# A change to a kernel

A Trainium2 kernel in raw Bass. Each change is traced through the code before it is run; then its result is given, and at the end why.

## The inputs

From the reference program:

~~~python
kernel_name = 'mk_recurrent_d1_jaxref_r8_f4af7a'
~~~

The reference program's inputs, by name, type and shape:

~~~text
L0_attn_x: float32 [4, 256, 512]
L0_attn_wq: float32 [512, 4096]
L0_attn_wk: float32 [512, 1024]
L0_attn_wv: float32 [512, 1024]
L0_attn_wo: float32 [4096, 512]
L0_ffn_w1: int32 [5504, 64]
L0_ffn_s1: float32 [11008]
L0_ffn_w2: int32 [5504, 64]
L0_ffn_s2: float32 [11008]
L0_ffn_w3: int32 [5504, 64]
L0_ffn_s3: float32 [11008]
~~~

## The kernel

This version passes the check below. Parts that the changes do not touch are left out, as marked.

~~~python
from contextlib import ExitStack
import numpy as np
import concourse.bass as bass
from concourse import mybir
B, SEQ, D = 4, 256, 512
HD, NQ, NKV = 128, 32, 8
GH = NQ // NKV
HALF = HD // 2
F = 1376
GROUP = 64
P = 128
TOK = B * SEQ
NT = TOK // P
DT = D // P
IT = 512
FT = -(-F // P)
FR = F - (FT - 1) * P
PK = D // 2
R2 = F * D // 2 // GROUP // P
EPS = 1e-5
SM = float(HD) ** -0.5
NEG = -3.0e38
TOP = 3.0e38
RING = 5
CHUNKS = 6 + GH
ALL_W = CHUNKS * NKV
ALL_Y = NT * NKV
C_COS, C_SIN, C_MASK, C_ID, C_W = 0, SEQ, 2 * SEQ, 2 * SEQ + 3 * P, 2 * SEQ + 4 * P
def build(nc, x, wq, wk, wv, wo, w1, s1, w2, s2, w3, s3, const, out):
    f32, f32r, i32 = mybir.dt.float32, mybir.dt.float32r, mybir.dt.int32
    ALU, ACT = mybir.AluOpType, mybir.ActivationFunctionType
# ... lines 32 to 41 left out
    with ctx:
        def sb(name, shape, dt, at=ctx):
            return at.enter_context(nc.sbuf_tensor(name, shape, dt))
        def sem(name):
            return ctx.enter_context(nc.semaphore(name))
        gate = sb("gate", [P, NT, D], f32)
        cst = sb("cst", [P, C_W], f32)
        cos, sin = cst[:, C_COS:C_COS + SEQ], cst[:, C_SIN:C_SIN + SEQ]
        mask, ident = cst[:, C_MASK:C_MASK + 3 * P], cst[:, C_ID:C_ID + P]
        raw = sb("raw", [P, RING, D], f32)
        xh = sb("xh", [P, DT, TOK], f32r)
        xl = sb("xl", [P, DT, TOK], f32r)
        main = ctx.enter_context(ExitStack())
# ... lines 55 to 87 left out
        q = sb("q", [P, GH, IT], f32, main)
        qh = sb("qh", [P, GH, 2, P], f32r, main)
        ql = sb("ql", [P, GH, 2, P], f32r, main)
        probs = sb("probs", [P, 2 * GH, 3 * P], f32, main)
        vh = sb("vh", [P, 2, IT // P, HD], f32r, main)
        vl = sb("vl", [P, 2, IT // P, HD], f32r, main)
        pace = sb("pace", [P, 2 * GH], f32, main)
        nmx = sb("nmx", [P, 2 * GH, 2], f32, main)
        rsum = sb("rsum", [P, 2 * GH, 2], f32, main)
        rinv = sb("rinv", [P, 2 * GH, 2], f32, main)
        ph = sb("ph", [P, 3, GH * P], f32r, main)
        pl = sb("pl", [P, 3, GH * P], f32r, main)
# ... lines 100 to 104 left out
        bank = [ctx.enter_context(nc.psum_tensor(f"bank{i}", [P, 512], f32)) for i in range(8)]
        S_B, PJ_B, T_B, O_B = bank[0:2], bank[2:4], bank[4:6], bank[6:8]
        X_B = (2, 3, 4, 5, 4, 5, 6, 7)
# ... lines 108 to 119 left out
        ab_ps, silu_done, h_done, hh_done, hl_done = (
            sem("ab_ps"), sem("silu_done"), sem("h_done"), sem("hh_done"), sem("hl_done"))
        ffn_ps, ffn_read, gate_done = sem("ffn_ps"), sem("ffn_read"), sem("gate_done")
        scores_ps, masked, exp_done, rinv_done, probs_done = (
            sem("scores_ps"), sem("masked"), sem("exp_done"), sem("rinv_done"), sem("probs_done"))
        proj_ps, cos_done, swapped, sin_done, rope_done = (
            sem("proj_ps"), sem("cos_done"), sem("swapped"), sem("sin_done"), sem("rope_done"))
        khq_done, klq_done = sem("khq_done"), sem("klq_done")
        vT_done, v_ps, vh_done, vl_done = sem("vT_done"), sem("v_ps"), sem("vh_done"), sem("vl_done")
        pT_ps, ph_done, pl_done = sem("pT_ps"), sem("ph_done"), sem("pl_done")
        o_ps, oh_done, ol_done = sem("o_ps"), sem("oh_done"), sem("ol_done")
        y_ps, acc_done = sem("y_ps"), sem("acc_done")
        wh_done, wl_done = sem("wh_done"), sem("wl_done")
        rest_mul, rest_done = sem("rest_mul"), sem("rest_done")
        final, last_final = sem("final"), sem("last_final")
        def wait(eng, s, value):
            if isinstance(value, int) and value <= 0:
                return
            eng.wait_ge(s, value)
        def cnt(per, g, bp, c):
            return 2 * per * g + (per * bp + c)
        def second(ap):
            return ap.rearrange("p (b t n) -> p b t n", b=2, t=2)[:, :, 1, :]
        def spread(ap, *sizes):
            return ap.to_broadcast(list(sizes))
        block = ctx.enter_context(nc.Block())
        def wo_chunk(g, h):
            return CHUNKS * g + (6 + h)
        def in_chunk(g, c):
            return CHUNKS * g + c
        @block.sync
        def _(sp):
            def load_x(i):
                sp.dma_start(xn[:, i, :], x_v[:, i, :]).then_inc(x_in[i], 16)
# ... lines 154 to 156 left out
            def load13(t):
                rows = P if t < FT - 1 else FR
                wait(sp, nib_done, t - 1)
                for m in range(2):
                    sp.dma_start(packed[0:rows, t % 2, m, :], w13_v[m][t * P:t * P + rows, :]) \
                        .then_inc(w13_in[t % 2], 16)
# ... lines 163 to 182 left out
            def load_in(w, g, c):
                src = (wk_v, wv_v)[c][:, :, bass.ds(g * HD, HD)] if c < 2 else \
                    wq_v[:, :, bass.ds(g * (GH * HD) + (c - 2) * HD, HD)]
                s = w if isinstance(w, int) else c + CHUNKS
                sp.dma_start(raw[:, s % RING, :].rearrange("p (t n) -> p t n", t=DT), src) \
                    .then_inc(raw_in[s % RING], 16)
# ... lines 189 to 219 left out
        def _(pool):
# ... lines 221 to 225 left out
            def hid_lo(t, s):
                for half in range(2):
                    pool.wait_ge(hh_done, 2 * t + (half + 1))
                    cols = slice(half * IT, half * IT + IT)
                    nc.gpsimd.tensor_tensor(hl[:, s, cols], act_h[:, half, :], hh[:, s, cols].bitcast(f32),
                                            ALU.subtract).then_inc(hl_done, 1)
# ... lines 232 to 243 left out
            def w_lo(w, slot, hi, lo):
                pool.wait_ge(wh_done, w + 1)
                nc.gpsimd.tensor_tensor(lo, raw[:, slot, :], hi.bitcast(f32), ALU.subtract).then_inc(wl_done, 1)
            def flat(ap):
                return ap.rearrange("p t n -> p (t n)")
            def lo_in(g, c):
                w_lo(in_chunk(g, c), c % RING, flat(wih[:, c]), flat(wil[:, c]))
            def lo_wo(g, h):
                w_lo(wo_chunk(g, h), (6 + h) % RING, woh[:, h, :], wol[:, h, :])
            def sin_part(g, bp, c):
                s = (5 * bp + c) % 2
                pool.wait_ge(swapped, cnt(5, g, bp, c + 1))
                v = swap[:, s, :].rearrange("p (b n) -> p b n", b=2)
                nc.gpsimd.tensor_tensor(v, v, spread(sin.unsqueeze(1), P, 2, SEQ), ALU.mult).then_inc(sin_done, 1)
                pool.wait_ge(sin_done, cnt(5, g, bp, c + 1))
                pool.wait_ge(cos_done, cnt(5, g, bp, c + 1))
                dst = q[:, c - 1, :] if c else k[:, bp, :]
                nc.gpsimd.tensor_tensor(dst, dst, swap[:, s, :], ALU.add).then_inc(rope_done, 1)
            pool.wait_ge(ab_ps, 4 * FT)
            for c in range(6):
                lo_in(0, c)
            hid_lo(10, 0)
            for c in range(5):
                sin_part(0, 0, c)
            def rest(t):
                pool.wait_ge(acc_done, 8 * (NKV - 2) + t + 1)
                pool.wait_ge(gate_done, NT)
                nc.gpsimd.tensor_tensor(acc[:, t, :], acc[:, t, :], gate[:, t, :], ALU.mult).then_inc(rest_mul, 1)
                w = ALL_W + t
                pool.wait_ge(rest_mul, t + 1)
                pool.wait_ge(raw_in[w % RING], 16 * (w // RING + 1))
                nc.gpsimd.tensor_tensor(acc[:, t, :], acc[:, t, :], raw[:, w % RING, :], ALU.add) \
                    .then_inc(rest_done, 1)
            def add_rest(t):
                pool.wait_ge(acc_done, 8 * (NKV - 1) + t + 1)
                nc.gpsimd.tensor_tensor(gate[:, t, :], gate[:, t, :], acc[:, t, :], ALU.add).then_inc(final, 1)
            def step(g, bp, last):
                ng, nbp = (g, 1) if bp == 0 else (g + 1, 0)
                more = not (last and bp == 1)
                w = bp == 0
                nxt = w and not last
                if not more:
                    for t in range(4, NT):
                        rest(t)
                        add_rest(t - 4)
                    for t in range(4, NT - 1):
                        add_rest(t)
                    return
                if more:
                    sin_part(ng, nbp, 0)
                if w:
                    lo_wo(g, 0)
                    lo_wo(g, 1)
                    lo_wo(g, 2)
                    lo_wo(g, 3)
                for c in range(1, 5):
                    sin_part(ng, nbp, c)
                if w and last:
                    for t in range(4):
                        rest(t)
                if nxt:
                    for c in range(6):
                        lo_in(g + 1, c)
            def group(g, last=False):
                step(g, 0, last)
                step(g, 1, last)
# ... lines 310 to 314 left out
        def _(act):
            def root(part):
                act.wait_ge(ln_small, 6 * part + 1)
                cols = slice(4 * part, 4 * part + 4)
                nc.scalar.activation(std[:, 1, cols], std[:, 0, cols], ACT.Sqrt).then_inc(std_done, 1)
            def x_hi(tiles):
                for i in tiles:
                    act.wait_ge(xT_ps, i + 1)
                    nc.scalar.activation(xh[:, :, i * P:(i + 1) * P],
                                         bank[X_B[i]][:, :].rearrange("p (t n) -> p t n", t=DT),
                                         ACT.Copy).then_inc(xh_done, 1)
            def w13_hi(t, s):
                for m in range(2):
                    act.wait_ge(W13_ps, 2 * t + (m + 1))
                    wait(act, ab_ps, 4 * t - 4)
                    nc.scalar.activation(W13h[:, s, m].rearrange("p t n -> p (t n)"), bank[m][:, :],
                                         ACT.Copy).then_inc(W13h_done, 1)
            def silu(t, half):
                act.wait_ge(ab_ps, 4 * t + (2 * half + 1))
                wait(act, hl_done, 2 * t + (half - 1))
                nc.scalar.activation(act_h[:, half, :], bank[2 + 2 * half][:, :], ACT.Silu).then_inc(silu_done, 1)
            def hid_hi(t, u, s, half):
                act.wait_ge(h_done, 2 * t + (half + 1))
                wait(act, ffn_read, 8 * u)
                nc.scalar.activation(hh[:, s, half * IT:half * IT + IT],
                                     act_h[:, half, :], ACT.Copy).then_inc(hh_done, 1)
# ... lines 341 to 383 left out
            def w_hi(slot, use, hi):
                act.wait_ge(raw_in[slot], 16 * use)
                nc.scalar.activation(hi, raw[:, slot, :], ACT.Copy).then_inc(wh_done, 1)
            def hi_in(g, c):
                wait(act, proj_ps, cnt(6, g, -1, c + 1))
                w_hi(c % RING, 2 * g + (c // RING + 1), wih[:, c].rearrange("p t n -> p (t n)"))
            def hi_wo(g, h):
                wait(act, y_ps, 8 * g)
                w_hi((6 + h) % RING, 2 * g + ((6 + h) // RING + 1), woh[:, h, :])
            def halves(g, bp, c):
                a = 5 * bp + c
                act.wait_ge(proj_ps, cnt(6, g, bp, (c + 2 if c else 1)))
                wait(act, rope_done, cnt(5, g, bp, c - 1))
                src = PJ_B[(c + 1 if c else 0) % 2]
                nc.scalar.activation(swap[0:HALF, a % 2, :], src[HALF:P, :], ACT.Copy)
                nc.scalar.activation(swap[HALF:P, a % 2, :], src[0:HALF, :], ACT.Copy).then_inc(swapped, 1)
            def kq_hi(g, bp, c):
                act.wait_ge(rope_done, cnt(5, g, bp, c + 1))
                if c:
                    nc.scalar.activation(qh[:, c - 1], second(q[:, c - 1]), ACT.Copy).then_inc(khq_done, 1)
                else:
                    wait(act, scores_ps, cnt(8, g, bp, -8))
                    nc.scalar.activation(kh[:, bp, :], k[:, bp, :], ACT.Copy).then_inc(khq_done, 1)
            def v_out(g, bp):
                act.wait_ge(proj_ps, cnt(6, g, bp, 2))
                wait(act, v_ps, cnt(1, g, bp, 0))
                nc.scalar.activation(vT[:, :], PJ_B[1][:, :], ACT.Copy).then_inc(vT_done, 1)
            def v_hi(g, bp, t_bank):
                act.wait_ge(v_ps, cnt(1, g, bp, 1))
                wait(act, o_ps, cnt(4, g, bp, -4))
                nc.scalar.activation(vh[:, bp].rearrange("p t n -> p (t n)"), t_bank[:, :],
                                     ACT.Copy).then_inc(vh_done, 1)
            def exps(g, bp, b, h):
                s = 4 * b + h
                act.wait_ge(masked, cnt(8, g, bp, s + 1))
                for i, (c0, c1) in enumerate(((0, P), (P, 3 * P))):
                    e = nc.scalar.activation(probs[:, s, c0:c1], probs[:, s, c0:c1], ACT.Exp,
                                             bias=nmx[:, s, i:i + 1], scale=-1.0, accum_out=rsum[:, s, i:i + 1])
                e.then_inc(exp_done, 1)
            def weigh(g, bp, b, h):
                s = 4 * b + h
                act.wait_ge(rinv_done, cnt(8, g, bp, s + 1))
                for i, (c0, c1) in enumerate(((0, P), (P, 3 * P))):
                    m = nc.scalar.activation(probs[:, s, c0:c1], probs[:, s, c0:c1], ACT.Copy,
                                             scale=rinv[:, s, i:i + 1])
                m.then_inc(probs_done, 1)
            def p_hi(g, bp, b, r):
                j = 4 * b + r
                act.wait_ge(pT_ps, cnt(6, g, bp, 3 * b + r + 1))
                wait(act, o_ps, cnt(4, g, bp, 2 * b))
                nc.scalar.activation(ph[:, r, :], T_B[(7 * bp + j) % 2][:, :], ACT.Copy).then_inc(ph_done, 1)
            def o_hi(g, bp, j):
                act.wait_ge(o_ps, cnt(4, g, bp, j + 1))
                wait(act, y_ps, cnt(4, g, bp, j - 3))
                nc.scalar.activation(oh[:, j].rearrange("p h n -> p (h n)"), O_B[j % 2][:, :],
                                     ACT.Copy).then_inc(oh_done, 1)
            act.wait_ge(ab_ps, 4 * FT)
            for c in range(6):
# ... lines 442 to 446 left out
            for t in range(NT):
                act.wait_ge(ffn_read, 5 * NT + t + 1)
                nc.scalar.activation(gate[:, t, :], gate[:, t, :], ACT.Silu).then_inc(gate_done, 1)
            halves(0, 0, 1)
            v_hi(0, 0, T_B[1])
            kq_hi(0, 0, 0)
            for c in range(2, 5):
                halves(0, 0, c)
                kq_hi(0, 0, c - 1)
# ... lines 456 to 458 left out
            def step(g, bp, last):
# ... lines 460 to 463 left out
                if not more:
                    p_hi(g, bp, 0, 0)
                    p_hi(g, bp, 0, 1)
                    exps(g, bp, 1, 2)
                    exps(g, bp, 1, 3)
                    weigh(g, bp, 1, 1)
                    p_hi(g, bp, 0, 2)
                    weigh(g, bp, 1, 2)
                    weigh(g, bp, 1, 3)
                    o_hi(g, bp, 0)
                    o_hi(g, bp, 1)
                    for r in range(3):
                        p_hi(g, bp, 1, r)
                    o_hi(g, bp, 2)
                    o_hi(g, bp, 3)
                    return
                for r in range(3):
                    p_hi(g, bp, 0, r)
                if more:
                    halves(ng, nbp, 0)
# ... lines 484 to 494 left out
                exps(g, bp, 1, 1)
                exps(g, bp, 1, 2)
                exps(g, bp, 1, 3)
                v_hi(ng, nbp, T_B[(7 * bp + 3) % 2])
                halves(ng, nbp, 2)
                kq_hi(ng, nbp, 0)
                p_hi(g, bp, 1, 0)
                halves(ng, nbp, 3)
                p_hi(g, bp, 1, 1)
                kq_hi(ng, nbp, 1)
                p_hi(g, bp, 1, 2)
                kq_hi(ng, nbp, 2)
                halves(ng, nbp, 4)
                kq_hi(ng, nbp, 3)
                o_hi(g, bp, 2)
                o_hi(g, bp, 3)
# ... lines 511 to 514 left out
                    exps(ng, nbp, 1, 0)
                    exps(ng, nbp, 1, 1)
                if nxt:
                    for c in range(6):
                        hi_in(g + 1, c)
            def group(g, last=False):
                step(g, 0, last)
                step(g, 1, last)
# ... lines 523 to 527 left out
        def _(dve):
            def small(i, part, fn, *args):
                dve.wait_ge(ln_small, 6 * part + i)
                fn(*args).then_inc(ln_small, 1)
# ... lines 532 to 550 left out
            def norm(i):
                nc.vector.tensor_scalar(xn[:, i, :], xn[:, i, :], mv[:, i, 0:1], std[:, 1, i:i + 1],
                                        ALU.subtract, ALU.mult).then_inc(xn_done, 1)
            def x_lo(i):
                dve.wait_ge(xh_done, i + 1)
                cols = slice(i * P, (i + 1) * P)
                nc.vector.tensor_tensor(xl[:, :, cols], bank[X_B[i]][:, :].rearrange("p (t n) -> p t n", t=DT),
                                        xh[:, :, cols].bitcast(f32), ALU.subtract).then_inc(xl_done, 1)
            def dequant13(t, s, use):
# ... lines 560 to 570 left out
                GS = 2 * DT
# ... lines 572 to 581 left out
            def hid(t, half):
                dve.wait_ge(silu_done, 2 * t + (half + 1))
                dve.wait_ge(ab_ps, 4 * t + (2 * half + 2))
                nc.vector.tensor_tensor(act_h[:, half, :], act_h[:, half, :], bank[3 + 2 * half][:, :],
                                        ALU.mult).then_inc(h_done, 1)
# ... lines 587 to 664 left out
            def cos_part(g, bp, c):
                dve.wait_ge(swapped, cnt(5, g, bp, c + 1))
                if c == 0:
                    wait(dve, scores_ps, cnt(8, g, bp, -8))
                dst = q[:, c - 1, :] if c else k[:, bp, :]
                nc.vector.tensor_tensor(dst.rearrange("p (b n) -> p b n", b=2),
                                        PJ_B[(c + 1 if c else 0) % 2][:, :].rearrange("p (b n) -> p b n", b=2),
                                        spread(cos.unsqueeze(1), P, 2, SEQ), ALU.mult).then_inc(cos_done, 1)
            def kq_lo(g, bp, c):
                dve.wait_ge(khq_done, cnt(5, g, bp, c + 1))
                if c:
                    nc.vector.tensor_tensor(ql[:, c - 1], second(q[:, c - 1]), qh[:, c - 1].bitcast(f32),
                                            ALU.subtract).then_inc(klq_done, 1)
                else:
                    nc.vector.tensor_tensor(kl[:, bp, :], k[:, bp, :], kh[:, bp, :].bitcast(f32),
                                            ALU.subtract).then_inc(klq_done, 1)
            def masking(g, bp, b, h0):
                wait(dve, pT_ps, cnt(6, g, bp, 3 * b - 3))
                for h in (h0, h0 + 1):
                    s = 4 * b + h
                    dve.wait_ge(scores_ps, cnt(8, g, bp, s + 1))
                    nc.vector.memset(pace[:, s:s + 1], 0.0)
                    for i, (c0, c1) in enumerate(((0, P), (P, 3 * P))):
                        m = nc.vector.tensor_tensor_reduce(
                            out=probs[:, s, c0:c1], in0=S_B[s % 2][:, c0:c1], in1=mask[:, c0:c1], scale=-SM,
                            scalar=TOP, op0=ALU.add, op1=ALU.min, accum_out=nmx[:, s, i:i + 1])
                    m.then_inc(masked, 1)
            def inverse(g, bp, b, h):
                s = 4 * b + h
                dve.wait_ge(exp_done, cnt(8, g, bp, s + 1))
                nc.vector.reciprocal(rinv[:, s, :], rsum[:, s, :]).then_inc(rinv_done, 1)
            def normalise(g, bp, b, h):
                s = 4 * b + h
                inverse(g, bp, b, h)
                dve.wait_ge(rinv_done, cnt(8, g, bp, s + 1))
                for i, (c0, c1) in enumerate(((0, P), (P, 3 * P))):
                    m = nc.vector.tensor_scalar(probs[:, s, c0:c1], probs[:, s, c0:c1], rinv[:, s, i:i + 1], None,
                                                ALU.mult)
                m.then_inc(probs_done, 1)
            def p_lo(g, bp, b, r):
                dve.wait_ge(ph_done, cnt(6, g, bp, 3 * b + r + 1))
                nc.vector.tensor_tensor(pl[:, r, :], T_B[(7 * bp + 4 * b + r) % 2][:, :], ph[:, r, :].bitcast(f32),
                                        ALU.subtract).then_inc(pl_done, 1)
            def v_lo(g, bp, t_bank):
                dve.wait_ge(vh_done, cnt(1, g, bp, 1))
                nc.vector.tensor_tensor(vl[:, bp].rearrange("p t n -> p (t n)"), t_bank[:, :],
                                        vh[:, bp].rearrange("p t n -> p (t n)").bitcast(f32),
                                        ALU.subtract).then_inc(vl_done, 1)
            def o_lo(g, bp, j):
                dve.wait_ge(oh_done, cnt(4, g, bp, j + 1))
                nc.vector.tensor_tensor(ol[:, j].rearrange("p h n -> p (h n)"), O_B[j % 2][:, :],
                                        oh[:, j].rearrange("p h n -> p (h n)").bitcast(f32),
                                        ALU.subtract).then_inc(ol_done, 1)
            def accumulate(g, bp, t):
                dve.wait_ge(y_ps, cnt(4, g, bp, t + 1))
# ... lines 720 to 723 left out
                else:
                    nc.vector.tensor_tensor(a, a, o, ALU.add).then_inc(acc_done, 1)
            def finish(bp, t):
                n = 4 * bp + t
                dve.wait_ge(y_ps, cnt(4, NKV - 1, bp, t + 1))
                dve.wait_ge(rest_done, n + 1)
                nc.vector.tensor_tensor(gate[:, n, :], O_B[t % 2][:, :], gate[:, n, :], ALU.mult).then_inc(acc_done, 1)
                if n == NT - 1:
                    dve.wait_ge(acc_done, ALL_Y)
                    nc.vector.tensor_tensor(gate[:, n, :], gate[:, n, :], acc[:, n, :], ALU.add) \
                        .then_inc(last_final, 1)
# ... lines 735 to 737 left out
            cos_part(0, 0, 1)
            v_lo(0, 0, T_B[1])
            kq_lo(0, 0, 0)
            for c in range(2, 5):
                cos_part(0, 0, c)
                kq_lo(0, 0, c - 1)
            kq_lo(0, 0, 4)
# ... lines 745 to 749 left out
            def step(g, bp, last):
                ng, nbp = (g, 1) if bp == 0 else (g + 1, 0)
                more = not (last and bp == 1)
                if not more:
# ... lines 754 to 758 left out
                    inverse(g, bp, 1, 2)
                    finish(0, 3)
                    inverse(g, bp, 1, 3)
                    p_lo(g, bp, 0, 2)
                    o_lo(g, bp, 0)
                    o_lo(g, bp, 1)
                    p_lo(g, bp, 1, 0)
                    p_lo(g, bp, 1, 1)
                    finish(1, 0)
                    p_lo(g, bp, 1, 2)
                    finish(1, 1)
                    o_lo(g, bp, 2)
                    o_lo(g, bp, 3)
                    finish(1, 2)
                    finish(1, 3)
                    return
                for r in range(3):
                    p_lo(g, bp, 0, r)
                if more:
                    cos_part(ng, nbp, 0)
# ... lines 779 to 785 left out
                normalise(g, bp, 1, 2)
                normalise(g, bp, 1, 3)
                if more:
                    v_lo(ng, nbp, T_B[(7 * bp + 3) % 2])
                    cos_part(ng, nbp, 2)
                    kq_lo(ng, nbp, 0)
                    p_lo(g, bp, 1, 0)
                cos_part(ng, nbp, 3)
                p_lo(g, bp, 1, 1)
                kq_lo(ng, nbp, 1)
                p_lo(g, bp, 1, 2)
                kq_lo(ng, nbp, 2)
                if more:
                    cos_part(ng, nbp, 4)
# ... lines 800 to 824 left out
            def group(g, last=False):
                step(g, 0, last)
                step(g, 1, last)
# ... lines 828 to 832 left out
        def _(pe):
            def three(out_, pairs, ahead=None):
                n = len(pairs)
                for i, (sh, sl, mh, ml) in enumerate(pairs):
                    if ahead and i in ahead:
                        ahead[i]()
                    nc.tensor.matmul(out_, sh, mh, start=(i == 0), stop=False)
                    nc.tensor.matmul(out_, sh, ml, start=False, stop=False)
                    m = nc.tensor.matmul(out_, sl, mh, start=False, stop=(i == n - 1))
                return m
# ... lines 843 to 895 left out
            def turns2(*tiles):
                return [lambda t=t: w2_turn(t) for t in tiles]
# ... lines 898 to 913 left out
            def project(g, bp, c, ahead=None):
                if bp == 0:
                    pe.wait_ge(wl_done, in_chunk(g, c) + 1)
                if c == 3:
                    wait(pe, vT_done, cnt(1, g, bp, 1))
                else:
                    r = {0: -1, 1: 0, 2: 1, 4: 2, 5: 3}[c]
                    wait(pe, cos_done, cnt(5, g, bp, r))
                cols = slice(bp * IT, bp * IT + IT)
                three(PJ_B[c % 2][:, :],
                      [(wih[:, c, d, :], wil[:, c, d, :], xh[:, d, cols], xl[:, d, cols])
                       for d in range(DT)], ahead).then_inc(proj_ps, 1)
            def v_turn(g, bp, t_bank):
                pe.wait_ge(vT_done, cnt(1, g, bp, 1))
                for t in range(IT // P):
                    i = nc.tensor.transpose(t_bank[:, t * P:(t + 1) * P], vT[:, t * P:(t + 1) * P], ident)
                i.then_inc(v_ps, 1)
            def scores(g, bp, b, h):
                s = 4 * b + h
                if b == 0:
                    pe.wait_ge(rope_done, cnt(5, g, bp, h + 2))
                wait(pe, masked, cnt(8, g, bp, s - 1))
                c = b * SEQ
                nc.tensor.matmul(S_B[s % 2][:, 0:P], q[:, h, c:c + P], k[:, bp, c:c + P], start=True, stop=True)
                if b == 0:
                    pe.wait_ge(klq_done, cnt(5, g, bp, h + 2))
                three(S_B[s % 2][:, P:3 * P], [(qh[:, h, b, :], ql[:, h, b, :], kh[:, bp, c:c + SEQ],
                                                kl[:, bp, c:c + SEQ])]).then_inc(scores_ps, 1)
            def p_turn(g, bp, b, r, last):
                j = 4 * b + r
                if r == 0:
                    pe.wait_ge(probs_done, cnt(8, g, bp, 4 * b + 4))
                if j == 5:
                    if last:
                        pe.wait_ge(pl_done, cnt(6, g, bp, 2))
                    else:
                        pe.wait_ge(vl_done, cnt(1, g, bp, 2))
                else:
                    wait(pe, pl_done, cnt(6, g, bp, {0: -1, 1: 0, 2: 1, 4: 3, 6: 4}[j]))
                    if j == 1:
                        pe.wait_ge(vl_done, cnt(1, g, bp, 1))
                for h in range(GH):
                    i = nc.tensor.transpose(T_B[(7 * bp + j) % 2][:, h * P:(h + 1) * P],
                                            probs[:, 4 * b + h, r * P:(r + 1) * P], ident)
                i.then_inc(pT_ps, 1)
            def attend(g, bp, b, late=False):
                pe.wait_ge(vl_done, cnt(1, g, bp, 1))
                for t in range(2):
                    j = 2 * b + t
                    if b == 0:
                        wait(pe, acc_done, cnt(4, g, bp, t - 1))
                    else:
                        pe.wait_ge(ol_done, cnt(4, g, bp, t + 1))
                    if late:
                        pe.wait_ge(acc_done, cnt(4, g, bp, t + 1))
                    blocks = ((0, 0),) if t == 0 else ((1, 0), (2, 1))
                    pe.wait_ge(pl_done, cnt(6, g, bp, 3 * b + (1 if t == 0 else 3)))
                    three(O_B[j % 2][:, :], [(vh[:, bp, 2 * b + kt, :], vl[:, bp, 2 * b + kt, :],
                                              ph[:, r, :], pl[:, r, :]) for r, kt in blocks]).then_inc(o_ps, 1)
            def out_project(g, bp, t, early=False):
                pe.wait_ge(ol_done, cnt(4, g, bp, t + 1 if t > 1 or early else t + 3))
                if t > 1:
                    pe.wait_ge(acc_done, cnt(4, g, bp, t - 1))
                if bp == 0 and t == 0:
                    pe.wait_ge(wl_done, wo_chunk(g, GH - 1) + 1)
                three(O_B[t % 2][:, :], [(oh[:, t, h, :], ol[:, t, h, :], woh[:, h, :], wol[:, h, :])
                                         for h in range(GH)]).then_inc(y_ps, 1)
            pe.wait_ge(h_done, 2 * FT)
            project(0, 0, 0)
# ... lines 983 to 994 left out
            def step(g, bp, last):
                begun = isinstance(g, int) and g == 0 and bp == 0
                ng, nbp = (g, 1) if bp == 0 else (g + 1, 0)
                more = not (last and bp == 1)
                if not more:
                    p_turn(g, bp, 0, 0, True)
                    p_turn(g, bp, 0, 1, True)
                    out_project(g, 0, 3)
                    p_turn(g, bp, 0, 2, True)
                    attend(g, bp, 0)
                    p_turn(g, bp, 1, 0, True)
                    p_turn(g, bp, 1, 1, True)
                    out_project(g, bp, 0, True)
                    p_turn(g, bp, 1, 2, True)
                    out_project(g, bp, 1, True)
                    attend(g, bp, 1, True)
                    out_project(g, bp, 2)
                    out_project(g, bp, 3)
                    return
                p_turn(g, bp, 0, 0, not more)
                p_turn(g, bp, 0, 1, not more)
                if not begun:
                    project(ng, nbp, 0)
                p_turn(g, bp, 0, 2, not more)
                if not begun:
                    project(ng, nbp, 1)
                attend(g, bp, 0)
                scores(g, bp, 1, 0)
                scores(g, bp, 1, 1)
                project(ng, nbp, 2)
                scores(g, bp, 1, 2)
                scores(g, bp, 1, 3)
                if more:
                    pe.wait_ge(pl_done, cnt(6, g, bp, 2))
                    v_turn(ng, nbp, T_B[(7 * bp + 3) % 2])
                    project(ng, nbp, 3)
                    project(ng, nbp, 4, {3: lambda: p_turn(g, bp, 1, 0, False)})
                p_turn(g, bp, 1, 1, False)
                project(ng, nbp, 5, {2: lambda: p_turn(g, bp, 1, 2, False)})
                attend(g, bp, 1)
                if more:
                    scores(ng, nbp, 0, 0)
                    scores(ng, nbp, 0, 1)
                out_project(g, bp, 0)
                scores(ng, nbp, 0, 2)
                scores(ng, nbp, 0, 3)
                if last:
                    out_project(g, bp, 1)
                    scores(ng, nbp, 1, 0)
                    scores(ng, nbp, 1, 1)
                    out_project(g, bp, 2)
                    scores(ng, nbp, 1, 2)
                    scores(ng, nbp, 1, 3)
                    return
                out_project(g, bp, 1)
                out_project(g, bp, 2)
                out_project(g, bp, 3)
            def group(g, last=False):
                step(g, 0, last)
                step(g, 1, last)
# ... lines 1055 to 1058 left out
def constants():
# ... lines 1060 to 1063 left out
    c[:, C_COS:C_COS + SEQ] = np.concatenate([cos, cos])
    c[:, C_SIN:C_SIN + SEQ] = np.concatenate([-sin, sin])
    i, j = np.arange(P)[:, None], np.arange(P)[None, :]
    for n, ok in enumerate((j <= i, j > i, j <= i)):
        c[:, C_MASK + n * P:C_MASK + (n + 1) * P] = np.where(ok, 0.0, NEG)
    c[:, C_ID:C_ID + P] = np.eye(P)
    return c
_INS = ["L0_attn_x", "L0_attn_wq", "L0_attn_wk", "L0_attn_wv", "L0_attn_wo",
        "L0_ffn_w1", "L0_ffn_s1", "L0_ffn_w2", "L0_ffn_s2", "L0_ffn_w3", "L0_ffn_s3"]
def kernel(**inputs):
# ... lines 1074 to 1079 left out
    for name, a in [(n, inputs[n]) for n in _INS] + [("constants", constants())]:
        a = _np.ascontiguousarray(a)
        arrays[f"in_{name}"] = a
        args.append(nc.dram_tensor(f"in_{name}", a.shape, _mybir.dt.from_np(a.dtype), kind="ExternalInput").ap())
    args.append(nc.dram_tensor("out_0", (B, SEQ, D), _mybir.dt.float32, kind="ExternalOutput").ap())
# ... lines 1085 to 1088 left out
~~~

## The check

Each version is built for the chip and then run in the instruction-level simulator with its race detector on. The run must end, and the outputs must be finite and agree with the reference within bounds. A version can fail by a data race, a semaphore race, a deadlock, NaN or inf, wrong values, a read of memory that it has not written, or a refusal by the build. The simulator fills memory that was never written with NaN and refuses most reads of bytes that still belong to an earlier tile.

## Change 1, to the kernel above

~~~diff
--- before.py
+++ after.py
@@ -25,7 +25,7 @@
 CHUNKS = 6 + GH
 ALL_W = CHUNKS * NKV
 ALL_Y = NT * NKV
-C_COS, C_SIN, C_MASK, C_ID, C_W = 0, SEQ, 2 * SEQ, 2 * SEQ + 3 * P, 2 * SEQ + 4 * P
+C_COS, C_SIN, C_MASK, C_ID, C_W = 0, SEQ, 2 * SEQ, 2 * SEQ + 4 * P, 2 * SEQ + 5 * P
 def build(nc, x, wq, wk, wv, wo, w1, s1, w2, s2, w3, s3, const, out):
     f32, f32r, i32 = mybir.dt.float32, mybir.dt.float32r, mybir.dt.int32
     ALU, ACT = mybir.AluOpType, mybir.ActivationFunctionType
@@ -47,7 +47,8 @@
         gate = sb("gate", [P, NT, D], f32)
         cst = sb("cst", [P, C_W], f32)
         cos, sin = cst[:, C_COS:C_COS + SEQ], cst[:, C_SIN:C_SIN + SEQ]
-        mask, ident = cst[:, C_MASK:C_MASK + 3 * P], cst[:, C_ID:C_ID + P]
+        causal, plain, far, keep = [cst[:, C_MASK + n * P:C_MASK + (n + 1) * P] for n in range(4)]
+        ident = cst[:, C_ID:C_ID + P]
         raw = sb("raw", [P, RING, D], f32)
         xh = sb("xh", [P, DT, TOK], f32r)
         xl = sb("xl", [P, DT, TOK], f32r)
@@ -88,10 +89,11 @@
         q = sb("q", [P, GH, IT], f32, main)
         qh = sb("qh", [P, GH, 2, P], f32r, main)
         ql = sb("ql", [P, GH, 2, P], f32r, main)
-        probs = sb("probs", [P, 2 * GH, 3 * P], f32, main)
+        probs = sb("probs", [P, 2 * GH, 2 * P], f32, main)
+        vd = sb("vd", [P, 2, HD], f32, main)
         vh = sb("vh", [P, 2, IT // P, HD], f32r, main)
         vl = sb("vl", [P, 2, IT // P, HD], f32r, main)
-        pace = sb("pace", [P, 2 * GH], f32, main)
+        pace = sb("pace", [P, 4 * GH], f32, main)
         nmx = sb("nmx", [P, 2 * GH, 2], f32, main)
         rsum = sb("rsum", [P, 2 * GH, 2], f32, main)
         rinv = sb("rinv", [P, 2 * GH, 2], f32, main)
@@ -120,12 +122,13 @@
         ab_ps, silu_done, h_done, hh_done, hl_done = (
             sem("ab_ps"), sem("silu_done"), sem("h_done"), sem("hh_done"), sem("hl_done"))
         ffn_ps, ffn_read, gate_done = sem("ffn_ps"), sem("ffn_read"), sem("gate_done")
-        scores_ps, masked, exp_done, rinv_done, probs_done = (
-            sem("scores_ps"), sem("masked"), sem("exp_done"), sem("rinv_done"), sem("probs_done"))
+        scores_ps, merged, masked, exp_done, rinv_done, probs_done = (
+            sem("scores_ps"), sem("merged"), sem("masked"), sem("exp_done"), sem("rinv_done"), sem("probs_done"))
         proj_ps, cos_done, swapped, sin_done, rope_done = (
             sem("proj_ps"), sem("cos_done"), sem("swapped"), sem("sin_done"), sem("rope_done"))
         khq_done, klq_done = sem("khq_done"), sem("klq_done")
         vT_done, v_ps, vh_done, vl_done = sem("vT_done"), sem("v_ps"), sem("vh_done"), sem("vl_done")
+        vd_copied, vd_done, vdh_done, vdl_done, kept = sem("vd_copied"), sem("vd_done"), sem("vdh_done"), sem("vdl_done"), sem("kept")
         pT_ps, ph_done, pl_done = sem("pT_ps"), sem("ph_done"), sem("pl_done")
         o_ps, oh_done, ol_done = sem("o_ps"), sem("oh_done"), sem("ol_done")
         y_ps, acc_done = sem("y_ps"), sem("acc_done")
@@ -265,6 +268,14 @@
             hid_lo(10, 0)
             for c in range(5):
                 sin_part(0, 0, c)
+            def near(g, bp, b):
+                m = spread(keep.unsqueeze(1), P, GH, P)
+                for p_, s_, out_ in ((ph, ph_done, ph), (pl, pl_done, pl)):
+                    pool.wait_ge(s_, cnt(4, g, bp, 2 * b + 2))
+                    wait(pool, o_ps, cnt(4, g, bp, 2 * b))
+                    nc.gpsimd.tensor_tensor(out_[:, 2, :].rearrange("p (h n) -> p h n", h=GH),
+                                            p_[:, 1, :].bitcast(f32).rearrange("p (h n) -> p h n", h=GH), m,
+                                            ALU.mult).then_inc(kept, 1)
             def rest(t):
                 pool.wait_ge(acc_done, 8 * (NKV - 2) + t + 1)
                 pool.wait_ge(gate_done, NT)
@@ -283,12 +294,18 @@
                 w = bp == 0
                 nxt = w and not last
                 if not more:
-                    for t in range(4, NT):
+                    near(g, bp, 0)
+                    rest(3)
+                    rest(4)
+                    near(g, bp, 1)
+                    add_rest(0)
+                    for t in range(5, NT):
                         rest(t)
                         add_rest(t - 4)
                     for t in range(4, NT - 1):
                         add_rest(t)
                     return
+                near(g, bp, 0)
                 if more:
                     sin_part(ng, nbp, 0)
                 if w:
@@ -296,13 +313,19 @@
                     lo_wo(g, 1)
                     lo_wo(g, 2)
                     lo_wo(g, 3)
-                for c in range(1, 5):
-                    sin_part(ng, nbp, c)
+                sin_part(ng, nbp, 1)
+                sin_part(ng, nbp, 2)
+                near(g, bp, 1)
+                sin_part(ng, nbp, 3)
+                if nxt:
+                    lo_in(g + 1, 0)
+                    lo_in(g + 1, 1)
+                sin_part(ng, nbp, 4)
                 if w and last:
-                    for t in range(4):
+                    for t in range(3):
                         rest(t)
                 if nxt:
-                    for c in range(6):
+                    for c in range(2, 6):
                         lo_in(g + 1, c)
             def group(g, last=False):
                 step(g, 0, last)
@@ -411,27 +434,30 @@
             def v_hi(g, bp, t_bank):
                 act.wait_ge(v_ps, cnt(1, g, bp, 1))
                 wait(act, o_ps, cnt(4, g, bp, -4))
-                nc.scalar.activation(vh[:, bp].rearrange("p t n -> p (t n)"), t_bank[:, :],
+                nc.scalar.activation(vh[:, bp, 0::2, :], t_bank[:, :].rearrange("p (t n) -> p t n", n=HD)[:, 0::2, :],
                                      ACT.Copy).then_inc(vh_done, 1)
+            def vd_hi(g, bp):
+                act.wait_ge(vd_done, cnt(1, g, bp, 1))
+                nc.scalar.activation(vh[:, bp, 1::2, :], vd[:, :, :], ACT.Copy).then_inc(vdh_done, 1)
             def exps(g, bp, b, h):
                 s = 4 * b + h
                 act.wait_ge(masked, cnt(8, g, bp, s + 1))
-                for i, (c0, c1) in enumerate(((0, P), (P, 3 * P))):
+                for i, (c0, c1) in enumerate(((0, P), (P, 2 * P))):
                     e = nc.scalar.activation(probs[:, s, c0:c1], probs[:, s, c0:c1], ACT.Exp,
                                              bias=nmx[:, s, i:i + 1], scale=-1.0, accum_out=rsum[:, s, i:i + 1])
                 e.then_inc(exp_done, 1)
             def weigh(g, bp, b, h):
                 s = 4 * b + h
                 act.wait_ge(rinv_done, cnt(8, g, bp, s + 1))
-                for i, (c0, c1) in enumerate(((0, P), (P, 3 * P))):
+                for i, (c0, c1) in enumerate(((0, P), (P, 2 * P))):
                     m = nc.scalar.activation(probs[:, s, c0:c1], probs[:, s, c0:c1], ACT.Copy,
                                              scale=rinv[:, s, i:i + 1])
                 m.then_inc(probs_done, 1)
             def p_hi(g, bp, b, r):
-                j = 4 * b + r
-                act.wait_ge(pT_ps, cnt(6, g, bp, 3 * b + r + 1))
+                j = 3 * b + r
+                act.wait_ge(pT_ps, cnt(4, g, bp, 2 * b + r + 1))
                 wait(act, o_ps, cnt(4, g, bp, 2 * b))
-                nc.scalar.activation(ph[:, r, :], T_B[(7 * bp + j) % 2][:, :], ACT.Copy).then_inc(ph_done, 1)
+                nc.scalar.activation(ph[:, r, :], T_B[(5 * bp + j) % 2][:, :], ACT.Copy).then_inc(ph_done, 1)
             def o_hi(g, bp, j):
                 act.wait_ge(o_ps, cnt(4, g, bp, j + 1))
                 wait(act, y_ps, cnt(4, g, bp, j - 3))
@@ -449,6 +475,7 @@
                 nc.scalar.activation(gate[:, t, :], gate[:, t, :], ACT.Silu).then_inc(gate_done, 1)
             halves(0, 0, 1)
             v_hi(0, 0, T_B[1])
+            vd_hi(0, 0)
             kq_hi(0, 0, 0)
             for c in range(2, 5):
                 halves(0, 0, c)
@@ -467,17 +494,16 @@
                     exps(g, bp, 1, 2)
                     exps(g, bp, 1, 3)
                     weigh(g, bp, 1, 1)
-                    p_hi(g, bp, 0, 2)
                     weigh(g, bp, 1, 2)
                     weigh(g, bp, 1, 3)
                     o_hi(g, bp, 0)
                     o_hi(g, bp, 1)
-                    for r in range(3):
+                    for r in range(2):
                         p_hi(g, bp, 1, r)
                     o_hi(g, bp, 2)
                     o_hi(g, bp, 3)
                     return
-                for r in range(3):
+                for r in range(2):
                     p_hi(g, bp, 0, r)
                 if more:
                     halves(ng, nbp, 0)
@@ -495,15 +521,18 @@
                 exps(g, bp, 1, 1)
                 exps(g, bp, 1, 2)
                 exps(g, bp, 1, 3)
-                v_hi(ng, nbp, T_B[(7 * bp + 3) % 2])
+                v_hi(ng, nbp, T_B[(5 * bp + 2) % 2])
                 halves(ng, nbp, 2)
                 kq_hi(ng, nbp, 0)
+                vd_hi(ng, nbp)
                 p_hi(g, bp, 1, 0)
+                p_hi(g, bp, 1, 1)
                 halves(ng, nbp, 3)
-                p_hi(g, bp, 1, 1)
                 kq_hi(ng, nbp, 1)
-                p_hi(g, bp, 1, 2)
                 kq_hi(ng, nbp, 2)
+                if nxt:
+                    hi_in(g + 1, 0)
+                    hi_in(g + 1, 1)
                 halves(ng, nbp, 4)
                 kq_hi(ng, nbp, 3)
                 o_hi(g, bp, 2)
@@ -515,7 +544,7 @@
                     exps(ng, nbp, 1, 0)
                     exps(ng, nbp, 1, 1)
                 if nxt:
-                    for c in range(6):
+                    for c in range(2, 6):
                         hi_in(g + 1, c)
             def group(g, last=False):
                 step(g, 0, last)
@@ -679,15 +708,19 @@
                     nc.vector.tensor_tensor(kl[:, bp, :], k[:, bp, :], kh[:, bp, :].bitcast(f32),
                                             ALU.subtract).then_inc(klq_done, 1)
             def masking(g, bp, b, h0):
-                wait(dve, pT_ps, cnt(6, g, bp, 3 * b - 3))
+                wait(dve, pT_ps, cnt(4, g, bp, 2 * b - 2))
                 for h in (h0, h0 + 1):
                     s = 4 * b + h
+                    own, both = S_B[s % 2][:, 0:P], S_B[s % 2][:, 2 * P:3 * P]
                     dve.wait_ge(scores_ps, cnt(8, g, bp, s + 1))
-                    nc.vector.memset(pace[:, s:s + 1], 0.0)
-                    for i, (c0, c1) in enumerate(((0, P), (P, 3 * P))):
+                    nc.vector.memset(pace[:, 2 * s:2 * s + 1], 0.0)
+                    nc.vector.copy_predicated(both, far.bitcast(i32), S_B[s % 2][:, P:2 * P]).then_inc(merged, 1)
+                    dve.wait_ge(merged, cnt(8, g, bp, s + 1))
+                    nc.vector.memset(pace[:, 2 * s + 1:2 * s + 2], 0.0)
+                    for i, (src, add) in enumerate(((own, causal), (both, plain))):
                         m = nc.vector.tensor_tensor_reduce(
-                            out=probs[:, s, c0:c1], in0=S_B[s % 2][:, c0:c1], in1=mask[:, c0:c1], scale=-SM,
-                            scalar=TOP, op0=ALU.add, op1=ALU.min, accum_out=nmx[:, s, i:i + 1])
+                            out=probs[:, s, i * P:(i + 1) * P], in0=src, in1=add, scale=-SM, scalar=TOP,
+                            op0=ALU.add, op1=ALU.min, accum_out=nmx[:, s, i:i + 1])
                     m.then_inc(masked, 1)
             def inverse(g, bp, b, h):
                 s = 4 * b + h
@@ -697,19 +730,28 @@
                 s = 4 * b + h
                 inverse(g, bp, b, h)
                 dve.wait_ge(rinv_done, cnt(8, g, bp, s + 1))
-                for i, (c0, c1) in enumerate(((0, P), (P, 3 * P))):
+                for i, (c0, c1) in enumerate(((0, P), (P, 2 * P))):
                     m = nc.vector.tensor_scalar(probs[:, s, c0:c1], probs[:, s, c0:c1], rinv[:, s, i:i + 1], None,
                                                 ALU.mult)
                 m.then_inc(probs_done, 1)
             def p_lo(g, bp, b, r):
-                dve.wait_ge(ph_done, cnt(6, g, bp, 3 * b + r + 1))
-                nc.vector.tensor_tensor(pl[:, r, :], T_B[(7 * bp + 4 * b + r) % 2][:, :], ph[:, r, :].bitcast(f32),
+                dve.wait_ge(ph_done, cnt(4, g, bp, 2 * b + r + 1))
+                nc.vector.tensor_tensor(pl[:, r, :], T_B[(5 * bp + 3 * b + r) % 2][:, :], ph[:, r, :].bitcast(f32),
                                         ALU.subtract).then_inc(pl_done, 1)
             def v_lo(g, bp, t_bank):
+                tiles = t_bank[:, :].rearrange("p (t n) -> p t n", n=HD)
+                wait(dve, vdl_done, cnt(1, g, bp, 0))
+                dve.wait_ge(v_ps, cnt(1, g, bp, 1))
+                nc.vector.tensor_copy(vd[:, :, :], tiles[:, 1::2, :]).then_inc(vd_copied, 1)
+                dve.wait_ge(vd_copied, cnt(1, g, bp, 1))
+                nc.vector.tensor_tensor(vd[:, :, :], vd[:, :, :], tiles[:, 0::2, :], ALU.subtract).then_inc(vd_done, 1)
                 dve.wait_ge(vh_done, cnt(1, g, bp, 1))
-                nc.vector.tensor_tensor(vl[:, bp].rearrange("p t n -> p (t n)"), t_bank[:, :],
-                                        vh[:, bp].rearrange("p t n -> p (t n)").bitcast(f32),
+                nc.vector.tensor_tensor(vl[:, bp, 0::2, :], tiles[:, 0::2, :], vh[:, bp, 0::2, :].bitcast(f32),
                                         ALU.subtract).then_inc(vl_done, 1)
+            def vd_lo(g, bp):
+                dve.wait_ge(vdh_done, cnt(1, g, bp, 1))
+                nc.vector.tensor_tensor(vl[:, bp, 1::2, :], vd[:, :, :], vh[:, bp, 1::2, :].bitcast(f32),
+                                        ALU.subtract).then_inc(vdl_done, 1)
             def o_lo(g, bp, j):
                 dve.wait_ge(oh_done, cnt(4, g, bp, j + 1))
                 nc.vector.tensor_tensor(ol[:, j].rearrange("p h n -> p (h n)"), O_B[j % 2][:, :],
@@ -738,6 +780,7 @@
             cos_part(0, 0, 1)
             v_lo(0, 0, T_B[1])
             kq_lo(0, 0, 0)
+            vd_lo(0, 0)
             for c in range(2, 5):
                 cos_part(0, 0, c)
                 kq_lo(0, 0, c - 1)
@@ -759,20 +802,18 @@
                     inverse(g, bp, 1, 2)
                     finish(0, 3)
                     inverse(g, bp, 1, 3)
-                    p_lo(g, bp, 0, 2)
                     o_lo(g, bp, 0)
                     o_lo(g, bp, 1)
                     p_lo(g, bp, 1, 0)
                     p_lo(g, bp, 1, 1)
                     finish(1, 0)
-                    p_lo(g, bp, 1, 2)
                     finish(1, 1)
                     o_lo(g, bp, 2)
                     o_lo(g, bp, 3)
                     finish(1, 2)
                     finish(1, 3)
                     return
-                for r in range(3):
+                for r in range(2):
                     p_lo(g, bp, 0, r)
                 if more:
                     cos_part(ng, nbp, 0)
@@ -786,14 +827,14 @@
                 normalise(g, bp, 1, 2)
                 normalise(g, bp, 1, 3)
                 if more:
-                    v_lo(ng, nbp, T_B[(7 * bp + 3) % 2])
+                    v_lo(ng, nbp, T_B[(5 * bp + 2) % 2])
                     cos_part(ng, nbp, 2)
                     kq_lo(ng, nbp, 0)
                     p_lo(g, bp, 1, 0)
+                    p_lo(g, bp, 1, 1)
+                    vd_lo(ng, nbp)
                 cos_part(ng, nbp, 3)
-                p_lo(g, bp, 1, 1)
                 kq_lo(ng, nbp, 1)
-                p_lo(g, bp, 1, 2)
                 kq_lo(ng, nbp, 2)
                 if more:
                     cos_part(ng, nbp, 4)
@@ -940,24 +981,25 @@
                 three(S_B[s % 2][:, P:3 * P], [(qh[:, h, b, :], ql[:, h, b, :], kh[:, bp, c:c + SEQ],
                                                 kl[:, bp, c:c + SEQ])]).then_inc(scores_ps, 1)
             def p_turn(g, bp, b, r, last):
-                j = 4 * b + r
+                j = 3 * b + r
                 if r == 0:
                     pe.wait_ge(probs_done, cnt(8, g, bp, 4 * b + 4))
-                if j == 5:
+                if j == 4:
                     if last:
-                        pe.wait_ge(pl_done, cnt(6, g, bp, 2))
+                        pe.wait_ge(pl_done, cnt(4, g, bp, 1))
                     else:
                         pe.wait_ge(vl_done, cnt(1, g, bp, 2))
                 else:
-                    wait(pe, pl_done, cnt(6, g, bp, {0: -1, 1: 0, 2: 1, 4: 3, 6: 4}[j]))
+                    wait(pe, pl_done, cnt(4, g, bp, {0: -1, 1: 0, 3: 2}[j]))
                     if j == 1:
                         pe.wait_ge(vl_done, cnt(1, g, bp, 1))
                 for h in range(GH):
-                    i = nc.tensor.transpose(T_B[(7 * bp + j) % 2][:, h * P:(h + 1) * P],
+                    i = nc.tensor.transpose(T_B[(5 * bp + j) % 2][:, h * P:(h + 1) * P],
                                             probs[:, 4 * b + h, r * P:(r + 1) * P], ident)
                 i.then_inc(pT_ps, 1)
             def attend(g, bp, b, late=False):
                 pe.wait_ge(vl_done, cnt(1, g, bp, 1))
+                pe.wait_ge(vdl_done, cnt(1, g, bp, 1))
                 for t in range(2):
                     j = 2 * b + t
                     if b == 0:
@@ -967,9 +1009,10 @@
                     if late:
                         pe.wait_ge(acc_done, cnt(4, g, bp, t + 1))
                     blocks = ((0, 0),) if t == 0 else ((1, 0), (2, 1))
-                    pe.wait_ge(pl_done, cnt(6, g, bp, 3 * b + (1 if t == 0 else 3)))
+                    pe.wait_ge(pl_done, cnt(4, g, bp, 2 * b + t + 1))
                     three(O_B[j % 2][:, :], [(vh[:, bp, 2 * b + kt, :], vl[:, bp, 2 * b + kt, :],
-                                              ph[:, r, :], pl[:, r, :]) for r, kt in blocks]).then_inc(o_ps, 1)
+                                              ph[:, r, :], pl[:, r, :]) for r, kt in blocks],
+                          {1: lambda: pe.wait_ge(kept, cnt(4, g, bp, 2 * b + 2))}).then_inc(o_ps, 1)
             def out_project(g, bp, t, early=False):
                 pe.wait_ge(ol_done, cnt(4, g, bp, t + 1 if t > 1 or early else t + 3))
                 if t > 1:
@@ -1000,12 +1043,10 @@
                     p_turn(g, bp, 0, 0, True)
                     p_turn(g, bp, 0, 1, True)
                     out_project(g, 0, 3)
-                    p_turn(g, bp, 0, 2, True)
                     attend(g, bp, 0)
                     p_turn(g, bp, 1, 0, True)
                     p_turn(g, bp, 1, 1, True)
                     out_project(g, bp, 0, True)
-                    p_turn(g, bp, 1, 2, True)
                     out_project(g, bp, 1, True)
                     attend(g, bp, 1, True)
                     out_project(g, bp, 2)
@@ -1015,8 +1056,6 @@
                 p_turn(g, bp, 0, 1, not more)
                 if not begun:
                     project(ng, nbp, 0)
-                p_turn(g, bp, 0, 2, not more)
-                if not begun:
                     project(ng, nbp, 1)
                 attend(g, bp, 0)
                 scores(g, bp, 1, 0)
@@ -1025,12 +1064,12 @@
                 scores(g, bp, 1, 2)
                 scores(g, bp, 1, 3)
                 if more:
-                    pe.wait_ge(pl_done, cnt(6, g, bp, 2))
-                    v_turn(ng, nbp, T_B[(7 * bp + 3) % 2])
+                    pe.wait_ge(pl_done, cnt(4, g, bp, 1))
+                    v_turn(ng, nbp, T_B[(5 * bp + 2) % 2])
                     project(ng, nbp, 3)
-                    project(ng, nbp, 4, {3: lambda: p_turn(g, bp, 1, 0, False)})
-                p_turn(g, bp, 1, 1, False)
-                project(ng, nbp, 5, {2: lambda: p_turn(g, bp, 1, 2, False)})
+                    project(ng, nbp, 4, {1: lambda: p_turn(g, bp, 1, 0, False),
+                                         3: lambda: p_turn(g, bp, 1, 1, False)})
+                project(ng, nbp, 5)
                 attend(g, bp, 1)
                 if more:
                     scores(ng, nbp, 0, 0)
@@ -1064,8 +1103,8 @@
     c[:, C_COS:C_COS + SEQ] = np.concatenate([cos, cos])
     c[:, C_SIN:C_SIN + SEQ] = np.concatenate([-sin, sin])
     i, j = np.arange(P)[:, None], np.arange(P)[None, :]
-    for n, ok in enumerate((j <= i, j > i, j <= i)):
-        c[:, C_MASK + n * P:C_MASK + (n + 1) * P] = np.where(ok, 0.0, NEG)
+    for n, block in enumerate((np.where(j <= i, 0.0, NEG), np.zeros((P, P)), j > i, i <= j)):
+        c[:, C_MASK + n * P:C_MASK + (n + 1) * P] = block
     c[:, C_ID:C_ID + P] = np.eye(P)
     return c
 _INS = ["L0_attn_x", "L0_attn_wq", "L0_attn_wk", "L0_attn_wv", "L0_attn_wo",
~~~

### Trace

1. Hunks in order.
- Constants: `C_W` grows by P. `mask` becomes `causal, plain, far, keep`.
- Buffers: `probs` 3P→2P per head, new `vd`, `pace` twice as wide.
- Semaphores: `merged`, `vd_copied`, `vd_done`, `vdh_done`, `vdl_done`, `kept`.
- Pool: `near` writes `ph[:,2]` and `pl[:,2]`. `rest`, `lo_in` and `sin_part` are reordered.
- ACT: `v_hi` covers even tiles only, new `vd_hi`, `p_hi` twice per b, two `hi_in` calls earlier.
- DVE: `copy_predicated` in `masking`, a new `v_lo`, and `vd_lo`.
- PE: four `p_turn` per step, bank `(5*bp+j)%2`, waits on `vdl_done` and `kept`.
- `constants`: four blocks.

2. Space and indices. `probs` falls from 8·384·4 = 12288 to 8192 B. `vd` adds 1024 B, `pace` 32 B and `cst` 512 B, so the main-phase total falls. The layout that `main` shares with earlier buffers is in left-out lines, so no overlap can be read. `pace[:, 2s+1]` reaches 15 of 16. Six semaphores are a small addition against the 256 on the core, of which some are reserved.

3. Is the algebra right? Row i of the second tile sees keys j>i of tile 0 and j<=i of tile 1. `copy_predicated(both, far...)` puts the tile-0 score where j>i, and 1.0 bitcast to i32 is nonzero. Output is p·v0 + (p·keep)·(v1−v0). After the transpose the partition is the key, and `keep` is `i <= j` with i the partition, so key<=query. `blocks` pairs slot 2 with odd `vh`, which holds `vd`. Each row has 128 live keys, so `plain` is zero. The values agree.

4. `masking` legality and order. `copy_predicated` has one PSUM data input, an SBUF mask and a 4-byte PSUM output, which the Trainium skill's PSUM page allows. Whether the destination counts as a second input the Trainium skill does not say. The reduce waits on `merged`, `cnt(8,g,bp,s+1)`. The next `scores` into that bank waits on `masked`. Overwriting `probs` waits on `pT_ps` at −2 for b=0 and 0 for b=1, matching two turns per b. Closed.

5. T banks by hand. bp=0: j0→0, j1→1, v→0, j3→1, j4→0. bp=1: 1, 0, 1, 0, 1. Each use alternates.
- j0 waits for `pl_done` −1, the previous j3.
- j1 waits for 0, the previous j4.
- v waits for 1, which is j0.
- j3 waits for 2, which is j1.
- j4 waits for `vl_done` `cnt(1,g,bp,2)`, the v just turned.
- In the last step no v exists, so j4 (bank 1) follows j0 (bank 1) and waits for 1.

Reuse by PE closes.

6. `near`. Does it overwrite slot 2 too soon? It waits on `o_ps` at 2b, so the earlier `attend` is over. `attend` waits on `kept` at 2b+2 before pair i=1, and a call adds two. Does `p_hi` overwrite slot 1 under `near`? `p_hi` waits on `o_ps`, which follows `kept`. Closed for `pl` too, since `p_lo` follows `ph_done`.

7. Deadlock, middle step. `near(g,bp,1)` needs `p_hi(1,1)` and `p_lo(1,1)`. ACT reaches it after `halves(2)`, `kq_hi(0)` and `vd_hi`; these need `sin_part` 0, issued earlier on Pool. PE's two turns sit inside project 4, which needs `cos_done` for parts 0 and 1 only. `sin_part(2)` needs `halves(2)` and `cos_part(2)`, both before the `p` work. `halves(3)` needs `rope_done` 2 and `kq_hi(2)` needs 3, both before or independent of `near(1)`.

Early `hi_in(g+1,0..1)` needs `project(g,1,0..1)`, already issued. Pool's `lo_in` precedes `sin_part(4)`, and ACT's `hi_in` precedes `halves(4)`. `kq_hi(3)` needs `sin_part(3)`, before `lo_in`. No cycle in the printed lines; some SP load waits are left out.

8. Deadlock, last step. `finish(0,3)` needs `rest_done` 4: bp=0 gives three and Pool then runs `near(0)`, `rest(3)`. `near(0)` needs `p_lo(0,1)`, which presumably lies in left-out lines before `finish(0,3)`. `finish(1,0)` needs 5: `rest(4)` precedes `near(1)`, and `p_lo(1,1)` precedes `finish(1,0)`. `rest(5)` follows `near(1)` and `add_rest(0)`, whose `finish(0,0)` is earlier. Closed as far as printed.

9. `vd` lifetime. `v_lo` waits on `vdl_done` at `cnt(1,g,bp,0)`, so the previous `vd_lo`, and through `vdh_done` the previous `vd_hi`, are done. The in-place subtract waits on `vd_copied`, and `vd_hi` on `vd_done`. `attend` waits on `vdl_done`. The buffer closes.

10. What orders the readers of the v bank? The old `v_lo` began with `dve.wait_ge(vh_done, ...)`, so DVE read the bank only after ACT had. The new one begins with `dve.wait_ge(v_ps, cnt(1, g, bp, 1))`, then `tensor_copy(vd, tiles[:, 1::2, :])` and a subtract from `tiles[:, 0::2, :]`. ACT's `v_hi` likewise waits `act.wait_ge(v_ps, cnt(1, g, bp, 1))` and reads the same `t_bank`. The `vh_done` wait now comes after the two DVE reads.

11. Could another wait order them? First trip: ACT runs `halves(0,0,1)` then `v_hi`; DVE runs `cos_part(0,0,1)`, held by `swapped` = 2, then `v_lo`. `vdl_done` is skipped at 0. Both can then stand at `v_ps` = 1, and one increment releases both onto `T_B[1]`, all 128 partitions. Middle trip: ACT goes from `exps(1,3)` to `v_hi`; DVE goes from `normalise(1,3)` (held by `exp_done`) to `v_lo`. `exp_done` precedes `v_hi`, so it orders nothing of `v_hi`.

12. Do two reads matter? The Trainium skill's PSUM page says VectorE and ScalarE on one bank and quadrant at once raise a collision, reads against reads included, even on disjoint columns, and the readers get wrong data. Even versus odd tiles are only different columns of one 2 KiB bank, so the split does not help. Other printed pairs on one bank are ordered: `cos_part` waits on `swapped`, `p_lo` on `ph_done`, `o_lo` on `oh_done`. This pair is not.

13. Weighing. Values, counters, bank rotation and Pool's new work hold in the printed lines. The fault is the unordered ACT and DVE access to the v bank in `v_hi`/`v_lo`, possible from the first `v_turn` and in every step that turns v. The one doubt is whether the check reports read against read. The forecast is a PSUM bank conflict.

Verdict before the run: it fails with a data race (chance of passing: 33 in 100).

### Result

The version failed with a data race.

~~~text
PsumBankConflict: PSUM bank conflict (core 0): DVE READ(bank5) and the earlier Activation READ(bank5) both use PSUM bank 5, partitions 0-31, and nothing orders them: the earlier instruction is Activation instruction #118 and engine DVE is only synchronized with Activation instructions through #117.
Prior Instruction I-1055 : ACT Activation wait:S[v_ps]>=1 out=[dt.float32r@vh_set:[[1024, 128], [256, 2], [1, 128]]] in=[dt.float32@bank5_set:[[512, 128], [256, 2], [1, 128]], 0, 1, 0] func=ActivationFunctionType.Copy  update:S[vh_done]++1
Current Instruction I-2305 : DVE TensorCopy wait:S[v_ps]>=1 out=[dt.float32@vd_set:[[256, 128], [1, 256]]] in=[dt.float32@bank5_set+128:[[512, 128], [256, 2], [1, 128]]]  update:S[vd_copied]++1
~~~

## Trying a fix

Steps 10 to 12 already found this fault. In the message DVE instruction `I-2305`, the `tensor_copy` into `vd`, and ACT instruction `I-1055`, the copy of `v_hi`, both wait only for `v_ps` at 1 and read `bank5`, which is `T_B[1]`.

~~~diff
--- before.py
+++ after.py
@@ -742,9 +742,8 @@
                 tiles = t_bank[:, :].rearrange("p (t n) -> p t n", n=HD)
                 wait(dve, vdl_done, cnt(1, g, bp, 0))
-                dve.wait_ge(v_ps, cnt(1, g, bp, 1))
+                dve.wait_ge(vh_done, cnt(1, g, bp, 1))
                 nc.vector.tensor_copy(vd[:, :, :], tiles[:, 1::2, :]).then_inc(vd_copied, 1)
                 dve.wait_ge(vd_copied, cnt(1, g, bp, 1))
                 nc.vector.tensor_tensor(vd[:, :, :], vd[:, :, :], tiles[:, 0::2, :], ALU.subtract).then_inc(vd_done, 1)
-                dve.wait_ge(vh_done, cnt(1, g, bp, 1))
                 nc.vector.tensor_tensor(vl[:, bp, 0::2, :], tiles[:, 0::2, :], vh[:, bp, 0::2, :].bitcast(f32),
                                         ALU.subtract).then_inc(vl_done, 1)
~~~

`vh_done` follows `v_ps`, so one wait at the front puts all three DVE reads of the bank behind both the transposes and the ACT read. `v_hi` needs no `vd_done` of its own trip, and `vd_hi` comes later on ACT, so no cycle appears. No count changes. What remains is what the first fault may have hidden: `copy_predicated` in PSUM, `near`, and the left-out SP waits behind the earlier `hi_in`. The printed counts close, so passing is likely. Chance of passing: 85 in 100.

The patched version passed the check.

The run confirms that `vh_done` at the front of `v_lo` clears the conflict, and that `copy_predicated`, `near` and the earlier `hi_in` calls, which the forecast feared, pass the same check; the patched version was not run on a chip. The patch cures the fault. It gives up starting the copy into `vd` before `v_hi` has read the bank.

## Why change 1 failed

The rule is that two engines may not be in one bank and 32-partition quadrant at once, reads included. It comes from the message, and the Trainium skill's PSUM page agrees. That page measured an error and wrong data for colliding readers, so a chip would be harmed where the reads overlap in time (not run). Before the change, `v_lo` opened with `dve.wait_ge(vh_done, ...)`, and that wait protected its read.

The trace in hindsight. The forecast was right, and steps 10 to 12 decided it.

The recounted numbers hold: 12288 to 8192 B, six semaphores, the bank sequence of step 5, `rest_done` 4 and 5.

Step 2's main layout, step 7's SP waits and step 8's "presumably" rested on left-out lines, and so did its earlier `finish(0,0)`.

The result settles step 13's doubt: the check does report read against read. The patched version changes only the waits in `v_lo`: `vh_done` takes the place of `v_ps`, and the later `vh_done` wait goes. It leaves the order of the calls in steps 7 and 8 as it was, and passes. It leaves `copy_predicated` alone, so step 4's open question is settled for the build and the simulator, not for the chip.

To carry over. When a change adds or moves a PSUM access, check that waits order it against each other engine's access to the same bank and 32-partition quadrant, reads against reads included; different columns of one bank do not separate two engines.
